# A change to a kernel

A Trainium2 kernel in raw Bass. Each change is traced through the code before it is run; then its result is given, and at the end why.

## The kernel

This version passes the check below. Parts that the changes do not touch are left out, as marked.

~~~python
from contextlib import ExitStack
import concourse.bass as bass
import numpy as np
from concourse import mybir
ALU = mybir.AluOpType
ACT = mybir.ActivationFunctionType
F32 = mybir.dt.float32
BF16 = mybir.dt.bfloat16
I32 = mybir.dt.int32
U8 = mybir.dt.uint8
AX_X = mybir.AxisListType.X
P = 128
BATCH, S, D = 32, 64, 128
TOK = BATCH * S
NT = TOK // P
H, DH = 8, 64
NJ = H // 2
XH, XD = 16, 8
HH = XH // 2
XC = XD + 1
E, F = 8, 256
TOPK = 2
ROW = 132
CAP = TOK + P
JOBS = TOPK * TOK // P + E - 1
SPARE = JOBS - TOPK * TOK // P
SLOTS = E * CAP + SPARE * P
NOWHERE = 1 << 20
LN_EPS = 1e-5
RMS_EPS = float(np.finfo(np.float32).eps)
ROUTER_EPS = 1e-8
CLAMP = 10000.0
FAR = -1e30
C_ID = 0
C_HEAD = C_ID + P
C_BASE = C_HEAD + 8
C_REV = C_BASE + E
C_LANE = C_REV + E
C_EDGE = C_LANE + 1
C_TRI = C_EDGE + NT
C_HALF = C_TRI + E * E
C_SIDE = C_HALF + 2
C_ALL = C_SIDE + 2
# ... lines 44 to 64 left out
def decoder_layer(nc, x, ctx, ctxT, mask, wq, wk, wv, wo, wgate, rms, woutT, scalars,
                  gamma, beta, routerT, guT, downT, consts, bconsts, rows, tail, out):
    slots = nc.dram_tensor("slots", (SLOTS, ROW), F32, kind="Internal").ap()
    results = nc.dram_tensor("results", (TOPK * TOK, D), F32, kind="Internal").ap()
    with ExitStack() as stack:
        def sb(name, shape, dt=F32):
            return stack.enter_context(nc.sbuf_tensor(name, shape, dt))
        def sem(name):
            return stack.enter_context(nc.semaphore(name))
# ... lines 74 to 102 left out
        def two(name, shape, dt=F32):
            t = sb(name, [shape[0], 2] + shape[1:], dt)
            return [t[:, 0], t[:, 1]]
# ... lines 106 to 139 left out
        var2 = two("var2", [P, 2])
        rstd2 = two("rstd2", [P, 2])
# ... lines 142 to 165 left out
        bank = [stack.enter_context(nc.psum_tensor(f"bank{n}", [P, 512], F32)) for n in range(6)]
        wide = stack.enter_context(nc.psum_tensor("wide", [P, 1024], F32))
# ... lines 168 to 188 left out
        t_turned, tT_ready = sem("t_turned"), sem("tT_ready")
# ... lines 190 to 192 left out
        egate_ready, s_done, max_ready, shifted, probs_ready = (
            sem("egate_ready"), sem("s_done"), sem("max_ready"), sem("shifted"), sem("probs_ready"))
# ... lines 195 to 201 left out
        xq_turned, qbd_ready, xs_done, tanh_ready, ex_ready, vcb_ready = (
            sem("xq_turned"), sem("qbd_ready"), sem("xs_done"), sem("tanh_ready"), sem("ex_ready"),
            sem("vcb_ready"))
        ca_done, rden_ready, a_ready, a_turned, aT_ready, x2_done = (
            sem("ca_done"), sem("rden_ready"), sem("a_ready"), sem("a_turned"), sem("aT_ready"),
            sem("x2_done"))
        x2_ready, x2_stat, x2_mean, x2_var, x2_rstd = (
            sem("x2_ready"), sem("x2_stat"), sem("x2_mean"), sem("x2_var"), sem("x2_rstd"))
        res_ready, xhat_ready, xn_ready, xn_turned, xnT_ready, logit_done = (
            sem("res_ready"), sem("xhat_ready"), sem("xn_ready"), sem("xn_turned"),
            sem("xnT_ready"), sem("logit_done"))
        logit_ready, nmax_ready, elog_ready = sem("logit_ready"), sem("nmax_ready"), sem("elog_ready")
        picked = [sem(f"picked{n}") for n in range(PICK_STEPS)]
# ... lines 215 to 255 left out
        def after(eng, semaphore, tile):
            if isinstance(tile, int) and tile < 0:
                return
            eng.wait_ge(semaphore, tile + 1)
        def settle(eng):
            eng.nop(nofuse=True)
        def tiles_loop(eng, step):
            for i in range(-1, 5):
                step(i, i % 2)
            with eng.Fori(2, NT // 2 - 1) as n:
                step(n * 2 + 1, 1)
                step(n * 2 + 2, 0)
            for i in range(NT - 1, NT + 4):
                step(i, i % 2)
        def has(i, lag):
            return not isinstance(i, int) or 0 <= i - lag < NT
        def at(t3, i):
            return t3[:, bass.ds(i, 1), :].rearrange("p a b -> p (a b)")
        def last(t):
            return min(t, NT - 1) if isinstance(t, int) else t
        block = stack.enter_context(nc.Block())
        @block.sync
# ... lines 278 to 288 left out
            def load_ctx(t, p):
                after(sp, vcb_ready, t - 2)
                settle(sp)
                sp.dma_start(ctx_sb[p], ctx[bass.ds(t * P, P), :]).then_inc(l_ctx[p], 16)
                after(sp, xs_done, t - 2)
                settle(sp)
                sp.dma_start(ctxT_sb[p], ctxT[:, bass.ds(t * P, P)]).then_inc(l_ctxT[p], 16)
# ... lines 296 to 310 left out
            def load_job(j, k):
                after(sp, meta_ready, j - RING)
                after(sp, jtanh_ready, j - RING)
                after(sp, g_turned, j - RING)
                settle(sp)
                r = sp.value_load(table[0:1, bass.ds(j, 1)], min_val=0, max_val=SLOTS - P)
                sp.dma_start(g_sb[k][:, :], slots[bass.ds(r, P), :]).then_inc(l_job[k], 16)
# ... lines 318 to 323 left out
                load_job(j, j % RING)
            for k in range(RING):
                sp.wait_ge(y_out[k], 16 * len(range(k, JOBS, RING)))
            y_v = results.rearrange("(c t p) d -> p c t d", p=P, c=TOPK)
            q = NT // 4
            for n in range(4):
                for c in range(TOPK):
                    sp.dma_start(y_all[:, c, n * q:(n + 1) * q, :],
                                 y_v[:, c, n * q:(n + 1) * q, :]).then_inc(l_y[n], 16)
            o_v = out.rearrange("(t p) d -> p t d", p=P)
            for n in range(4):
                sp.wait_ge(sum_step, 2 * n + 2)
                sp.dma_start(o_v[:, n * q:(n + 1) * q, :],
                             res_all[:, n * q:(n + 1) * q, :]).then_inc(stored, 16)
            sp.wait_ge(stored, 64)
        @block.tensor
        def _(pe):
            def mm(o, l, r, start=True, stop=True, **kw):
                return pe.matmul(o, lhsT=l, rhs=r, start=start, stop=stop, **kw)
            def turn_t(t, p):
                after(pe, t_ready, t)
                after(pe, xnT_ready, t - 4)
                if isinstance(t, int) and t in (1, 2, 3):
                    after(pe, egate_ready, t - 1)
                pe.transpose(tr_ps[:, 0:P], t_sb[p], ident).then_inc(t_turned, 1)
            def project_q(t, p):
                after(pe, tT_ready, t)
                for j in range(NJ):
                    ins = mm(qk_ps[:, j, :], wq_sb[:, j * P:(j + 1) * P], tT_sb[p])
                ins.then_inc(q_done, 1)
            def project_k(t, p):
                for j in range(NJ):
                    ins = mm(bank[1][:, j * P:(j + 1) * P], wk_sb[:, j * P:(j + 1) * P], tT_sb[p])
                ins.then_inc(k_done, 1)
            def project_v(t, p):
                for b in range(2):
                    for r in range(2):
                        ins = mm(bank[2][r * 64:(r + 1) * 64, b * 256:(b + 1) * 256],
                                 tT_sb[p][:, b * S:(b + 1) * S], wv_sb[:, r * 256:(r + 1) * 256])
                ins.then_inc(v_done, 1)
            def gates(t, p):
                after(pe, aT_ready, t - 3)
                mm(gate_ps, tT_sb[p], wgate_sb[:, :]).then_inc(gate_done, 1)
            def scores(t, p):
                after(pe, k0_ready, t)
                after(pe, k1_ready, t)
                for j in range(NJ):
                    for b in range(2):
                        mm(bank[3][b * S:(b + 1) * S, j * P:(j + 1) * P],
                           qT_sb[p][:, j, b * S:(b + 1) * S],
                           kbd[p][:, j, b].rearrange("p a k -> p (a k)"), start=(j == 0),
                           stop=False, skip_group_check=True)
                mm(s_ps, ident_b, causal_b.unsqueeze(1).broadcast_to([P, H, S]), start=False,
                   skip_group_check=True).then_inc(s_done, 1)
            def turn_p(t, p):
                after(pe, weighed, t)
                after(pe, qT_ready, last(t + 1))
                pr = probs[p].rearrange("p h k -> p (h k)")
                for j in range(NJ):
                    ins = pe.transpose(qk_ps[:, j, :], pr[:, j * P:(j + 1) * P], ident)
                ins.then_inc(p_turned, 1)
            def attend(t, p):
                after(pe, pT_ready, t)
                for j in range(NJ):
                    for b in range(2):
                        ins = mm(oT_ps[:, j, b * S:(b + 1) * S],
                                 vbd[p][:, b, j].rearrange("p a e -> p (a e)"),
                                 pT_sb[:, j, b * S:(b + 1) * S])
                ins.then_inc(o_done, 1)
            def project_o(t, p):
                after(pe, oT_ready, t)
                after(pe, shifted, last(t + 1))
                for j in range(NJ):
                    ins = mm(bank[3][:, 0:D], oT_sb[:, j, :], wo_sb[:, j, :],
                             start=(j == 0), stop=(j == NJ - 1))
                ins.then_inc(wo_done, 1)
            def turn_xq(t, p):
                after(pe, xq_ready, t)
                pe.transpose(b5[:, 0:P], xq_sb[p], ident).then_inc(xq_turned, 1)
            def cross_scores(t, p):
                after(pe, qbd_ready, t)
                if isinstance(t, int):
                    pe.wait_ge(l_ctxT[p], 16 * (t // 2) + 16)
                else:
                    pe.wait_ge(l_ctxT[p], (t - p) * 8 + 16)
                settle(pe)
                for f in range(2):
                    for b in range(2):
                        ins = mm(wide[b * S:(b + 1) * S, f * 512:(f + 1) * 512],
                                 ctxT_sb[p][f * 64:(f + 1) * 64, b * S:(b + 1) * S],
                                 qbd[f * 64:(f + 1) * 64, :, b * S:(b + 1) * S])
                ins.then_inc(xs_done, 1)
            def cross_attend(t, p):
                after(pe, ex_ready, t)
                after(pe, vcb_ready, t)
                for h in range(XH):
                    ins = mm(b5[(h % 2) * 64:(h % 2) * 64 + 64,
                                (h // 2) * 2 * XC:(h // 2 + 1) * 2 * XC],
                             ex_sb[p][:, h, :], vcb[p][:, h].rearrange("p b c -> p (b c)"))
                ins.then_inc(ca_done, 1)
            def turn_a(t, p):
                after(pe, a_ready, t)
                if isinstance(t, int) and t == 0:
                    after(pe, tT_ready, t + 3)
                after(pe, logit_ready, t - 1)
                settle(pe)
                for b in range(2):
                    ins = pe.transpose(tr_ps[0:64, b * P:(b + 1) * P],
                                       a_sb[p][:, b].rearrange("p h d -> p (h d)"), ident)
                ins.then_inc(a_turned, 1)
            def cross_project(t, p):
                after(pe, aT_ready, t)
                if has(t + 1, 0):
                    after(pe, qbd_ready, t + 1)
                else:
                    after(pe, place_ready, t - 2)
                settle(pe)
                for b in range(2):
                    for r in range(2):
                        ins = mm(b5[b * S:(b + 1) * S, 0:D], aT_sb[p][:, b, r, :],
                                 woutT_sb[:, r, :], start=(r == 0), stop=(r == 1))
                ins.then_inc(x2_done, 1)
            def turn_xn(t, p):
                after(pe, xn_ready, t)
                if has(t + 3, 0):
                    after(pe, egate_ready, t + 3)
                pe.transpose(tr_ps[:, 0:P], xn_sb[p], ident).then_inc(xn_turned, 1)
            def route(t, p):
                if has(t + 4, 0):
                    after(pe, tT_ready, t + 4)
                else:
                    after(pe, xnT_ready, t)
                mm(logit_ps, xnT_sb[p], routerT_sb[:, :]).then_inc(logit_done, 1)
            def rank(t):
                after(pe, both_ready, t)
                for n in range(2):
                    mm(rank_ps[:, n], before_b, both_b[:, n], stop=False)
                    if n == 1:
                        mm(rank_ps[:, n], ones_b, both_b[:, 0], start=False, stop=False)
                    mm(rank_ps[:, n], ones_b, total_b[:, 0], start=False, stop=False)
                    ins = mm(rank_ps[:, n], ones_b, total_b[:, 1], start=False)
                ins.then_inc(rank_done, 2)
            def step(i, p):
                q = 1 - p
                if isinstance(i, int) and i < 0:
                    pe.wait_ge(l_c, 32)
                if isinstance(i, int) and i == 0:
                    pe.wait_ge(weights_ready, 5)
                    pe.wait_ge(zeroed, 1)
                if has(i, 0):
                    project_q(i, p)
                    project_k(i, p)
                if has(i, 2):
                    turn_xq(i - 2, p)
                if has(i, 0):
                    project_v(i, p)
                    gates(i, p)
                if has(i, 3):
                    cross_project(i - 3, q)
                if has(i, 1):
                    turn_p(i - 1, q)
                if has(i, 2):
                    cross_scores(i - 2, p)
                if has(i, 0):
                    scores(i, p)
                if has(i, 3):
                    turn_xn(i - 3, q)
                if has(i, 1):
                    attend(i - 1, q)
                if has(i, -1):
                    turn_t(i + 1, q)
                if has(i, 2):
                    cross_attend(i - 2, p)
                if has(i, 3):
                    route(i - 3, q)
                if has(i, 1):
                    project_o(i - 1, q)
                if has(i, 2):
                    turn_a(i - 2, p)
                if p == 1 and has(i, 4):
                    rank(i - 4)
            tiles_loop(pe, step)
            pe.wait_ge(total_ready, NT)
            pe.wait_ge(place_ready, NT)
            mm(rank_ps[:, 0], ones_b, total_b[:, 0], stop=False)
            mm(rank_ps[:, 0], ones_b, total_b[:, 1], start=False).then_inc(count_done, 1)
            pe.wait_ge(table_step, TABLE_STEPS)
            for c in range(2):
                ins = mm(bank[3][0:1, c * P:(c + 1) * P], jval[:, c:c + 1], ident)
            ins.then_inc(table_done, 1)
            pe.wait_ge(table_ready, 2)
            pe.wait_ge(l_w2, 48)
            def turn_g(j, k, lot):
                after(pe, gT_ready, j - 1)
                pe.wait_ge(l_job[k], lot * 16 + 16)
                pe.transpose(gT_ps, g_sb[k][:, 0:D], ident).then_inc(g_turned, 1)
            def gate_up(j, k, e):
                after(pe, gT_ready, j)
                mm(gu_ps[k][:, :], gT_sb[k][:, :], at(guT_sb, e)).then_inc(gu_done, 1)
            def turn_h(j, k):
                after(pe, hid_ready, j)
                for f in range(2):
                    ins = pe.transpose(hT_ps[k][:, f * P:(f + 1) * P],
                                       hid[k][:, f * P:(f + 1) * P], ident)
                ins.then_inc(h_turned, 1)
            def down(j, k, e):
                after(pe, hT_ready, j)
                after(pe, y_ready, j - 1)
                for f in range(2):
                    ins = mm(y_ps, hT_sb[k][:, f, :],
                             downT_sb[:, bass.ds(e, 1), f, :].rearrange("p a d -> p (a d)"),
                             start=(f == 0), stop=(f == 1))
                ins.then_inc(y_done, 1)
            def expert(j):
                return nc.values_load(
                    table[0:1, bass.ds(j + P, 1)], engines=[mybir.EngineType.PE], min_val=0,
                    max_val=E - 1,
                    skip_runtime_bounds_check_because="made on the chip as min(sum of flags, E - 1)")
            experts = {}
            def job_step(i, k, lot):
# ... lines 544 to 550 left out
                if job(i, -1):
                    turn_g(i + 1, (k + 1) % RING, lot + (1 if k == RING - 1 else 0))
                if job(i, 0):
                    gate_up(i, k % 3, experts[k])
# ... lines 555 to 560 left out
        def _(act):
# ... lines 562 to 565 left out
            def copy(o, i):
                return nc.scalar.activation(o, i, ACT.Copy)
            def turn_t(t, p):
                after(act, t_turned, t)
                copy(tT_sb[p], tr_ps[:, 0:P]).then_inc(tT_ready, 1)
            def evacuate(t, p):
                after(act, q_done, t)
                copy(qT_sb[p], qk_ps).then_inc(qT_ready, 1)
                after(act, k_done, t)
                copy(kbd[p][64:128, :, :, 1], k_ps[64:128]).then_inc(k1_ready, 1)
            def evacuate_v(t, p):
                after(act, v_done, t)
                copy(vbd[p][0:64, :, :, 0], v_ps[0:64]).then_inc(v0_ready, 1)
                copy(vbd[p][64:128, :, :, 1], v_ps[64:128]).then_inc(v1_ready, 1)
                after(act, gate_done, t)
                nc.scalar.activation(egate[p], gate_ps, ACT.Exp, scale=-1.0).then_inc(egate_ready, 1)
            def softmax(t, p):
                after(act, shifted, t)
                nc.scalar.activation(probs[p], probs[p], ACT.Exp).then_inc(probs_ready, 1)
            def turn_p(t):
                after(act, p_turned, t)
                copy(pT_sb[:, :, :], qk_ps).then_inc(pT_ready, 1)
            def turn_o(t):
                after(act, o_done, t)
                copy(oT_sb[:, :, :], oT_ps).then_inc(oT_ready, 1)
            def cross_tanh(t, p):
                after(act, xs_done, t)
                nc.scalar.activation(etanh[:, :], wide[:, :], ACT.Tanh,
                                     scale=xscale[:, 0:1]).then_inc(tanh_ready, 1)
            def cross_exp(t, p):
                after(act, tanh_ready, t)
                nc.scalar.activation(ex_sb[p].rearrange("p h q -> p (h q)"), etanh[:, :], ACT.Exp,
                                     scale=xscale[:, 1:2]).then_inc(ex_ready, 1)
            def turn_a(t, p):
                after(act, a_turned, t)
                copy(aT_sb[p].rearrange("p b r q -> p (b r q)"), tr_ps[0:64, :]).then_inc(aT_ready, 1)
            def turn_xn(t, p):
                after(act, xn_turned, t)
                nc.scalar.activation(xnT_sb[p], tr_ps[:, 0:P], ACT.Identity, bias=vecs[:, 2:3],
                                     scale=vecs[:, 1:2]).then_inc(xnT_ready, 1)
            def router_exp(t, p):
                after(act, nmax_ready, t)
                if p == 0 and not (isinstance(t, int) and t < 2):
                    act.wait_ge(picked[2], t)
                nc.scalar.activation(elog[:, p], logit[:, p], ACT.Exp, bias=nmax[:, p:p + 1],
                                     accum_out=esum[:, p:p + 1]).then_inc(elog_ready, 1)
            def step(i, p):
                q = 1 - p
                if isinstance(i, int) and i < 0:
                    act.wait_ge(l_w, 16 * 13)
                    nc.scalar.activation(xscale[:, 1:2], scal[:, 1:2], ACT.Exp).then_inc(xscale_ready, 1)
                if isinstance(i, int) and i == 0:
                    act.wait_ge(xscale_ready, 2)
                    act.wait_ge(zeroed, 1)
                if has(i, 0):
                    evacuate(i, p)
                    evacuate_v(i, p)
                if has(i, 1):
                    turn_p(i - 1)
                if has(i, 2):
                    cross_tanh(i - 2, p)
                    cross_exp(i - 2, p)
                if has(i, 3):
                    turn_xn(i - 3, q)
                if has(i, 0):
                    softmax(i, p)
                if has(i, 1):
                    turn_o(i - 1)
                if has(i, -1):
                    turn_t(i + 1, q)
                if has(i, 2):
                    turn_a(i - 2, p)
                if has(i, 3):
                    router_exp(i - 3, q)
            tiles_loop(act, step)
            def gate(j, k, kk):
                after(act, gu_done, j)
                nc.scalar.activation(jtanh[k][:, :], gu_ps[k][:, 0:F], ACT.Tanh,
                                     scale=g_sb[kk][:, D:D + 1]).then_inc(jtanh_ready, 1)
            def turn_h(j, k):
                after(act, h_turned, j)
                after(act, y_done, j - 3)
                copy(hT_sb[k][:, :, :].rearrange("p f t -> p (f t)"),
                     hT_ps[k][:, 0:F]).then_inc(hT_ready, 1)
            def turn_g(j, k):
                after(act, g_turned, j)
                after(act, gu_done, j - 3)
                nc.scalar.activation(gT_sb[k][:, :], gT_ps, ACT.Identity, bias=vecs[:, 2:3],
                                     scale=vecs[:, 1:2]).then_inc(gT_ready, 1)
            def job_step(i, k, lot):
                if job(i, -1):
                    turn_g(i + 1, (k + 1) % 3)
                if job(i, 0):
                    gate(i, k % 3, k)
                if job(i, 1):
                    turn_h(i - 1, (k + 2) % 3)
            jobs_loop(act, job_step)
        @block.vector
        def _(dve):
            def aggregate(mv, st, st_ready, mv_ready, t):
                after(dve, st_ready, t)
                settle(dve)
                nc.vector.bn_aggr(mv, st).then_inc(mv_ready, 1)
            def x_stats(t):
                if isinstance(t, int) and t == 0:
                    dve.wait_ge(l_x0, 16)
                if isinstance(t, int) and t == 2:
                    dve.wait_ge(l_x, 16)
                nc.vector.bn_stats(stat[:, :], at(x_all, t)).then_inc(a_stat, 1)
            def x_mean(t, p):
                aggregate(mv_a[p], stat[:, :], a_stat, a_mean, t)
            def x_var(t, p):
                after(dve, a_mean, t)
                nc.vector.tensor_scalar(var_a[p], mv_a[p][:, 1:2], 1.0 + RMS_EPS, RMS_EPS * LN_EPS,
                                        ALU.mult, ALU.add).then_inc(a_var, 1)
            def normalize(t, p):
                after(dve, a_rstd, t)
                after(dve, t_turned, t - 2)
                nc.vector.tensor_scalar(t_sb[p], at(x_all, t), mv_a[p][:, 0:1], rstd_a[p][:, 0:1],
                                        ALU.subtract, ALU.mult).then_inc(t_ready, 1)
            def evacuate(t, p):
                after(dve, k_done, t)
                nc.vector.tensor_copy(kbd[p][0:64, :, :, 0], k_ps[0:64]).then_inc(k0_ready, 1)
            def row_max(t, p):
                after(dve, s_done, t)
                nc.vector.tensor_reduce(rowmax[p], s_ps, AX_X, ALU.max).then_inc(max_ready, 1)
            def shift(t, p):
                after(dve, max_ready, t)
                after(dve, p_turned, t - 2)
                nc.vector.tensor_tensor(probs[p], s_ps, rowmax[p].unsqueeze(2).broadcast_to([P, H, S]),
                                        ALU.subtract).then_inc(shifted, 1)
            def sum_probs(t, p):
                after(dve, probs_ready, t)
                nc.vector.tensor_reduce(den[p], probs[p], AX_X, ALU.add).then_inc(den_ready, 1)
            def factor(t, p):
                after(dve, den_ready, t)
                after(dve, egate_ready, t)
                nc.vector.scalar_tensor_tensor(out=den[p], in0=egate[p], scalar=1.0, in1=den[p],
                                               op0=ALU.add, op1=ALU.mult).then_inc(fac_sum, 1)
            def invert(t, p):
                after(dve, fac_sum, t)
                nc.vector.reciprocal(fac[p], den[p]).then_inc(fac_ready, 1)
            def weigh(t, p):
                after(dve, fac_ready, t)
                nc.vector.tensor_tensor(probs[p], probs[p], fac[p].unsqueeze(2).broadcast_to([P, H, S]),
                                        ALU.mult).then_inc(weighed, 1)
            def residual1(t, p):
                after(dve, wo_done, t)
                nc.vector.tensor_tensor(x1_sb[p], bank[3][:, 0:D], at(x_all, t),
                                        ALU.add).then_inc(x1_ready, 1)
            def take_x1_stats(t, p):
                after(dve, x1_ready, t)
                nc.vector.bn_stats(stat1[:, :], x1_sb[p]).then_inc(x1_stat, 1)
            def take_x1_mean(t, p):
                aggregate(mv1[p], stat1[:, :], x1_stat, x1_mean, t)
            def x1_variance(t, p):
                after(dve, x1_mean, t)
                nc.vector.tensor_scalar(var1[p], mv1[p][:, 1:2], LN_EPS, None,
                                        ALU.add).then_inc(x1_var, 1)
            def cross_query(t, p):
                after(dve, x1_rstd, t)
                after(dve, xq_turned, t - 2)
                nc.vector.tensor_scalar(xq_sb[p], x1_sb[p], mv1[p][:, 0:1], rstd1[p][:, 0:1],
                                        ALU.subtract, ALU.mult).then_inc(xq_ready, 1)
            def spread_query(t, p):
                after(dve, xq_turned, t)
                after(dve, xs_done, t - 1)
                nc.vector.tensor_tensor(
                    qbd[:, :, :], b5[:, 0:P].unsqueeze(1).broadcast_to([P, 8, P]),
                    cst[:, C_HEAD:C_HEAD + 8].unsqueeze(2).broadcast_to([P, 8, P]),
                    ALU.mult).then_inc(qbd_ready, 1)
            def cross_invert(t, p):
                after(dve, ca_done, t)
                nc.vector.reciprocal(rden[:, :, :], ca_ps[:, :, :, XD]).then_inc(rden_ready, 1)
            def cross_weigh(t, p):
                after(dve, rden_ready, t)
                after(dve, a_turned, t - 2)
                for b in range(2):
                    ins = nc.vector.tensor_tensor(
                        a_sb[p][:, b], ca_ps[:, :, b, 0:XD],
                        rden[:, :, b:b + 1].broadcast_to([P, HH, XD]), ALU.mult)
                ins.then_inc(a_ready, 1)
            def residual2(t, p):
                after(dve, x2_done, t)
                after(dve, res_ready, t - 2)
                nc.vector.tensor_tensor(x2_sb[p], b5[:, 0:D], x1_sb[p], ALU.add).then_inc(x2_ready, 1)
            def take_x2_stats(t, p):
                after(dve, x2_ready, t)
                nc.vector.bn_stats(stat2[:, :], x2_sb[p]).then_inc(x2_stat, 1)
            def take_x2_mean(t, p):
                aggregate(mv2[p], stat2[:, :], x2_stat, x2_mean, t)
            def x2_variance(t, p):
                after(dve, x2_mean, t)
                nc.vector.tensor_scalar(var2[p][:, 0:1], mv2[p][:, 1:2], LN_EPS, None, ALU.add)
                nc.vector.tensor_scalar(var2[p][:, 1:2], mv2[p][:, 1:2], 1.0 + LN_EPS,
                                        LN_EPS * LN_EPS, ALU.mult, ALU.add).then_inc(x2_var, 1)
            def norm_x(t, p):
                after(dve, x2_rstd, t)
                after(dve, xn_turned, t - 2)
                after(dve, pay_ready, t - 2)
                nc.vector.tensor_scalar(xn_sb[p], x2_sb[p], mv2[p][:, 0:1], rstd2[p][:, 1:2],
                                        ALU.subtract, ALU.mult).then_inc(xn_ready, 1)
            def norm_xhat(t, p):
                nc.vector.tensor_scalar(xhat[p], x2_sb[p], mv2[p][:, 0:1], rstd2[p][:, 0:1],
                                        ALU.subtract, ALU.mult).then_inc(xhat_ready, 1)
            def clip_logits(t, p):
                after(dve, logit_done, t)
                nc.vector.tensor_scalar(logit[:, p], logit_ps, -CLAMP, CLAMP, ALU.max,
                                        ALU.min).then_inc(logit_ready, 1)
            def max_logit(t, p):
                after(dve, logit_ready, t)
                nc.vector.tensor_reduce(nmax[:, p:p + 1], logit[:, p], AX_X, ALU.max,
                                        negate=True).then_inc(nmax_ready, 1)
            rev2 = rev.unsqueeze(1).broadcast_to([P, 2, E])
            def choose(t, n):
                if n == 0:
                    after(dve, elog_ready, t + 1)
                    ins = nc.vector.tensor_scalar(esum1[:, :], esum[:, :], ROUTER_EPS, None, ALU.add)
                else:
                    after(dve, picked[n - 1], t + 1)
                if n == 1:
                    ins = nc.vector.reciprocal(einv[:, :], esum1[:, :])
                elif n == 2:
                    ins = nc.vector.tensor_tensor(
                        pr0[:, :, :], elog[:, :, :],
                        einv[:, :].unsqueeze(2).broadcast_to([P, 2, E]), ALU.mult)
                elif n == 3:
                    ins = nc.vector.tensor_scalar(pr1[:, :, :], pr0[:, :, :], ROUTER_EPS, 1.0,
                                                  ALU.max, ALU.min)
                elif n == 9:
                    ins = nc.vector.scalar_tensor_tensor(
                        out=pr2[:, :, :], in0=onehot[:, :, 0], scalar=-4.0, in1=pr1[:, :, :],
                        op0=ALU.mult, op1=ALU.add)
                elif n > 0:
                    k, pr = (0, pr1) if n < 9 else (1, pr2)
                    m = n - 4 - 6 * k
                    if m == 0:
                        ins = nc.vector.tensor_reduce(top[:, :, k], pr[:, :, :], AX_X, ALU.max)
                    elif m == 1:
                        ins = nc.vector.tensor_tensor(
                            largest[:, k], pr[:, :, :],
                            top[:, :, k].unsqueeze(2).broadcast_to([P, 2, E]), ALU.is_ge)
                    elif m == 2:
                        ins = nc.vector.tensor_tensor(first[:, k], largest[:, k], rev2, ALU.mult)
                    elif m == 3:
                        ins = nc.vector.tensor_reduce(pick[:, k], first[:, k], AX_X, ALU.max)
                    else:
                        ins = nc.vector.tensor_tensor(
                            onehot[:, :, k], rev2, pick[:, k].unsqueeze(2).broadcast_to([P, 2, E]),
                            ALU.is_equal)
                ins.then_inc(picked[n], 2)
            def chosen(t):
                after(dve, picked[PICK_STEPS - 1], t + 1)
                nc.vector.tensor_tensor(both_b[:, :, :], onehot[:, :, 0], onehot[:, :, 1],
                                        ALU.add).then_inc(both_ready, 2)
                if not (isinstance(t, int) and t < 2):
                    dve.wait_ge(scattered, t * 32)
                nc.vector.tensor_scalar(pay[:, :, :, D], top[:, :, :], 0.5, None, ALU.mult)
                nc.vector.scalar_tensor_tensor(out=pay[:, :, :, D + 1], in0=top[:, :, :],
                                               scalar=0.5, in1=top[:, :, :], op0=ALU.mult,
                                               op1=ALU.mult)
                nc.vector.tensor_copy(pay[:, :, :, D + 2].bitcast(I32), rows_sb[:, bass.ds(t, 2), :])
            def place_rows(t, n):
                if n == 0:
# ... lines 830 to 835 left out
                    nc.vector.tensor_tensor(total_b[:, :, :], total_b[:, :, :], both_b[:, :, :],
                                            ALU.add).then_inc(total_ready, 2)
                elif n == 1:
                    after(dve, place_ready, t + 1)
                    for k in range(TOPK):
                        ins = nc.vector.tensor_tensor(scratch[:, :, k], onehot[:, :, k],
                                                      place[:, :, :], ALU.mult)
                    ins.then_inc(at_place, 2)
                elif n == 2:
                    after(dve, at_place, t + 1)
                    nc.vector.tensor_reduce(slot_f[:, :, :], scratch[:, :, :, :], AX_X,
                                            ALU.add).then_inc(slot_sum, 2)
                else:
                    after(dve, slot_sum, t + 1)
                    nc.vector.tensor_copy(slot_i[:, :], slot_f[:, :, :].rearrange("p t k -> p (t k)")
# ... lines 851 to 856 left out
            def step(i, p):
                q = 1 - p
                if isinstance(i, int) and i == 0:
                    dve.wait_ge(zeroed, 1)
                    dve.wait_ge(l_w, 16 * 13)
# ... lines 862 to 875 left out
                                            ALU.add).then_inc(valid_ready, 1)
                    dve.wait_ge(valid_ready, 1)
                    nc.vector.tensor_tensor(
                        side_ok[:, :, :], valid[:, :].unsqueeze(2).broadcast_to([P, NT, 2]),
                        cst[:, C_SIDE:C_SIDE + 2].unsqueeze(1).broadcast_to([P, NT, 2]),
                        ALU.mult).then_inc(valid_ready, 1)
                pair = p == 1 and has(i, 4)
                def route(*steps):
                    if pair:
                        for n in steps:
                            choose(i - 5, n)
                def place(n):
                    if pair:
                        place_rows(i - 5, n)
                if has(i, 2):
                    cross_query(i - 2, p)
                if has(i, -1):
                    x_stats(i + 1)
                route(0)
                if has(i, -1):
                    x_mean(i + 1, q)
                if has(i, 2):
                    spread_query(i - 2, p)
                route(1)
                if has(i, 0):
                    evacuate(i, p)
                if has(i, -1):
                    x_var(i + 1, q)
                route(2)
                if has(i, 3):
                    residual2(i - 3, q)
                route(3)
                if has(i, 3):
                    take_x2_stats(i - 3, q)
                route(4)
                if has(i, 3):
                    take_x2_mean(i - 3, q)
                route(5)
                if has(i, 3):
                    x2_variance(i - 3, q)
                if has(i, -1):
                    normalize(i + 1, q)
                route(6)
                route(7)
                if has(i, 3):
                    norm_x(i - 3, q)
                if has(i, 0):
                    row_max(i, p)
                route(8)
                route(9)
                if has(i, 0):
                    shift(i, p)
                route(10)
                if has(i, 3):
                    norm_xhat(i - 3, q)
                route(11)
                if has(i, 0):
                    sum_probs(i, p)
                route(12)
                if has(i, 0):
                    factor(i, p)
                route(13)
                if has(i, 3):
                    clip_logits(i - 3, q)
                if has(i, 0):
                    invert(i, p)
                route(14)
                if has(i, 2):
                    cross_invert(i - 2, p)
                if has(i, 3):
                    max_logit(i - 3, q)
                if has(i, 2):
                    cross_weigh(i - 2, p)
                if pair:
                    chosen(i - 5)
                if has(i, 1):
                    residual1(i - 1, q)
                if has(i, 1):
                    take_x1_stats(i - 1, q)
                if has(i, 0):
                    weigh(i, p)
                if has(i, 1):
                    take_x1_mean(i - 1, q)
                place(0)
                if has(i, 1):
                    x1_variance(i - 1, q)
                place(1)
                place(2)
                place(3)
            tiles_loop(dve, step)
            n = [0]
            def chain(ins):
                n[0] += 1
                ins.then_inc(table_step, 1)
                dve.wait_ge(table_step, n[0])
            dve.wait_ge(count_done, 1)
            lane = cst[:, C_LANE:C_LANE + 1]
            chain(nc.vector.tensor_copy(counts[:, :], b5[:, 256:256 + E]))
            chain(nc.vector.tensor_tensor(
                over[:, :, :], counts[:, :].unsqueeze(2).broadcast_to([P, E, NT]),
                cst[:, C_EDGE:C_EDGE + NT].unsqueeze(1).broadcast_to([P, E, NT]), ALU.is_gt))
            chain(nc.vector.tensor_reduce(tiles[:, :], over[:, :, :], AX_X, ALU.add))
# ... lines 978 to 996 left out
            def gate(j, k):
                after(dve, jtanh_ready, j)
                nc.vector.scalar_tensor_tensor(out=jtanh[k][:, :], in0=jtanh[k][:, :], scalar=1.0,
                                               in1=gu_ps[k][:, 0:F], op0=ALU.add,
                                               op1=ALU.mult).then_inc(gated, 1)
                after(dve, gated, j)
                after(dve, h_turned, j - 3)
                nc.vector.tensor_tensor(hid[k][:, :], jtanh[k][:, :], gu_ps[k][:, F:2 * F],
                                        ALU.mult).then_inc(hid_ready, 1)
            def keep_meta(j, k):
                after(dve, g_turned, j)
                nc.vector.tensor_copy(meta[k][:, :], g_sb[k][:, D + 1:D + 3]).then_inc(meta_ready, 1)
            def scale(j, k, lot):
                after(dve, y_done, j)
                after(dve, meta_ready, j)
                if not (isinstance(j, int) and j < RING):
                    dve.wait_ge(y_out[k], lot * 16)
                nc.vector.tensor_scalar(y_sb[k][:, :], y_ps, meta[k][:, 0:1], None,
                                        ALU.mult).then_inc(y_ready, 1)
            def job_step(i, k, lot):
                if job(i, 0):
                    if not (isinstance(i, int) and i < RING):
                        dve.wait_ge(y_out[k], lot * 16)
                    keep_meta(i, k)
                    gate(i, k % 3)
                if job(i, 2):
                    scale(i - 2, (k - 2) % RING, lot - (1 if k < 2 else 0))
            jobs_loop(dve, job_step)
            q4 = NT // 4
# ... lines 1026 to 1034 left out
        def _(pool):
            def power(dst, src, semaphore):
                nc.gpsimd.tensor_tensor(dst, src, half[:, 0:dst.shape[1]], ALU.pow).then_inc(semaphore, 1)
            def values(t, p):
                if isinstance(t, int):
                    pool.wait_ge(l_ctx[p], 16 * (t // 2) + 16)
                else:
                    pool.wait_ge(l_ctx[p], (t - p) * 8 + 16)
                after(pool, ca_done, t - 2)
                ok = at(side_ok, t).unsqueeze(1)
                nc.gpsimd.tensor_tensor(
                    vcb[p][:, :, :, 0:XD],
                    ctx_sb[p].rearrange("p (h d) -> p h d", h=XH).unsqueeze(2).broadcast_to([P, XH, 2, XD]),
                    ok.unsqueeze(3).broadcast_to([P, XH, 2, XD]), ALU.mult)
                ins = nc.gpsimd.tensor_copy(vcb[p][:, :, :, XD], ok.broadcast_to([P, XH, 2]))
                ins.then_inc(vcb_ready, 1)
            def step(i, p):
                q = 1 - p
                if isinstance(i, int) and i < 0:
                    pool.wait_ge(l_c, 32)
                if isinstance(i, int) and i == 1:
                    pool.wait_ge(zeroed, 1)
                    pool.wait_ge(valid_ready, 2)
                if has(i, 3):
                    after(pool, x2_var, i - 3)
                    power(rstd2[q], var2[q], x2_rstd)
                if has(i, -1):
                    after(pool, a_var, i + 1)
                    power(rstd_a[q], var_a[q], a_rstd)
                if has(i, 3):
                    after(pool, xhat_ready, i - 3)
                    settle(pool)
                    nc.gpsimd.tensor_tensor(at(res_all, i - 3), x2_sb[q], xhat[q],
                                            ALU.add).then_inc(res_ready, 1)
                if p == 0 and has(i, 3):
                    after(pool, xn_ready, i - 3)
                    if not (isinstance(i, int) and i - 4 < 2):
                        pool.wait_ge(scattered, (i - 4) * 32)
                    settle(pool)
                    for n in range(2):
                        nc.gpsimd.tensor_copy(
                            pay[:, n, :, 0:D],
                            xn_sb[n].unsqueeze(1).broadcast_to([P, TOPK, D])).then_inc(pay_ready, 1)
                if has(i, 1):
                    values(i - 1, q)
                    after(pool, x1_var, i - 1)
                    power(rstd1[q], var1[q], x1_rstd)
                if p == 1 and has(i, 4):
                    after(pool, slot_ready, i - 4)
                    after(pool, pay_ready, i - 4)
                    settle(pool)
                    for n in range(2):
                        for k in range(TOPK):
                            c = n * TOPK + k
                            nc.gpsimd.indirect_dma_start(
                                slots, bass.IndirectOffsetOnAxis(slot_i[:, c:c + 1], 0),
                                pay[:, n, k, :], None, bounds_check=SLOTS - 1,
                                oob_is_err=False).then_inc(scattered, 16)
            tiles_loop(pool, step)
            def job_step(i, k, lot):
                if job(i, 2):
                    kk = (k - 2) % RING
                    after(pool, y_ready, i - 2)
                    settle(pool)
                    nc.gpsimd.indirect_dma_start(
                        results, bass.IndirectOffsetOnAxis(meta[kk][:, 1:2].bitcast(I32), 0),
                        y_sb[kk][:, :], None, bounds_check=TOPK * TOK - 1,
                        oob_is_err=False).then_inc(y_out[kk], 16)
            jobs_loop(pool, job_step)
PICK_STEPS = 15
TABLE_STEPS = 12
RING = 6
def job(i, lag):
    return not isinstance(i, int) or 0 <= i - lag < JOBS
def jobs_loop(eng, step):
    for i in range(-1, RING):
        step(i, i % RING, i // RING)
    with eng.Fori(1, (JOBS - 1) // RING) as lot:
        for k in range(RING):
            step(lot * RING + k, k, lot)
    for i in range((JOBS - 1) // RING * RING, JOBS + 2):
        step(i, i % RING, i // RING)
def kernel(**inputs):
# ... lines 1118 to 1147 left out
    for name, value in arrays.items():
        value = np.ascontiguousarray(value)
        feed[f"in_{name}"] = value
        args.append(nc.dram_tensor(f"in_{name}", value.shape, mybir.dt.from_np(value.dtype),
                                   kind="ExternalInput").ap())
    args.append(nc.dram_tensor("out_y", (TOK, D), F32, kind="ExternalOutput").ap())
# ... lines 1154 to 1157 left out
~~~

## The check

Each version is built for the chip and then run in the instruction-level simulator with its race detector on. The run must end, and the outputs must be finite and agree with the reference within bounds. A version can fail by a data race, a semaphore race, a deadlock, NaN or inf, wrong values, a read of memory that it has not written, or a refusal by the build. The simulator fills memory that was never written with NaN and refuses most reads of bytes that still belong to an earlier tile. The race detector takes semaphore waits and drains, with what follows from them, as order. Queue order serves between TensorE's matmuls and transposes, except in the row-tile case below; on another engine it does not order a compute instruction's write after an earlier compute instruction's read, whatever the distance. It also counts as data races, when nothing orders them, two engines on one PSUM bank and 32-partition quadrant, reads included; two matmuls from different row tiles of one tiling mode into one bank and quadrant; and two Pool instructions in which different Q7 cores both read or both write the same 16 partitions, the cores being counted from each operand's start partition. A wait on an engine's compute instruction covers its earlier compute instructions. Most reads of SBUF or PSUM bytes last written under another tensor's name are refused, padding included.

## Change 1, to the kernel above

~~~diff
--- before.py
+++ after.py
@@ -342,9 +342,7 @@
                 return pe.matmul(o, lhsT=l, rhs=r, start=start, stop=stop, **kw)
             def turn_t(t, p):
                 after(pe, t_ready, t)
-                after(pe, xnT_ready, t - 4)
-                if isinstance(t, int) and t in (1, 2, 3):
-                    after(pe, egate_ready, t - 1)
+                after(pe, egate_ready, t - 1)
                 pe.transpose(tr_ps[:, 0:P], t_sb[p], ident).then_inc(t_turned, 1)
             def project_q(t, p):
                 after(pe, tT_ready, t)
@@ -414,6 +412,7 @@
                                  qbd[f * 64:(f + 1) * 64, :, b * S:(b + 1) * S])
                 ins.then_inc(xs_done, 1)
             def cross_attend(t, p):
+                after(pe, x2_ready, t - 1)
                 after(pe, ex_ready, t)
                 after(pe, vcb_ready, t)
                 for h in range(XH):
@@ -433,9 +432,7 @@
                 ins.then_inc(a_turned, 1)
             def cross_project(t, p):
                 after(pe, aT_ready, t)
-                if has(t + 1, 0):
-                    after(pe, qbd_ready, t + 1)
-                else:
+                if not has(t + 1, 0):
                     after(pe, place_ready, t - 2)
                 settle(pe)
                 for b in range(2):
@@ -445,14 +442,15 @@
                 ins.then_inc(x2_done, 1)
             def turn_xn(t, p):
                 after(pe, xn_ready, t)
-                if has(t + 3, 0):
+                if has(t + 4, 0):
+                    after(pe, tT_ready, t + 4)
+                elif has(t + 3, 0):
                     after(pe, egate_ready, t + 3)
+                else:
+                    after(pe, aT_ready, t)
                 pe.transpose(tr_ps[:, 0:P], xn_sb[p], ident).then_inc(xn_turned, 1)
             def route(t, p):
-                if has(t + 4, 0):
-                    after(pe, tT_ready, t + 4)
-                else:
-                    after(pe, xnT_ready, t)
+                after(pe, xnT_ready, t)
                 mm(logit_ps, xnT_sb[p], routerT_sb[:, :]).then_inc(logit_done, 1)
             def rank(t):
                 after(pe, both_ready, t)
@@ -473,21 +471,19 @@
                 if has(i, 0):
                     project_q(i, p)
                     project_k(i, p)
+                    project_v(i, p)
                 if has(i, 2):
                     turn_xq(i - 2, p)
                 if has(i, 0):
-                    project_v(i, p)
                     gates(i, p)
-                if has(i, 3):
-                    cross_project(i - 3, q)
                 if has(i, 1):
                     turn_p(i - 1, q)
+                if has(i, 0):
+                    scores(i, p)
                 if has(i, 2):
                     cross_scores(i - 2, p)
-                if has(i, 0):
-                    scores(i, p)
-                if has(i, 3):
-                    turn_xn(i - 3, q)
+                if has(i, 3):
+                    cross_project(i - 3, q)
                 if has(i, 1):
                     attend(i - 1, q)
                 if has(i, -1):
@@ -495,9 +491,11 @@
                 if has(i, 2):
                     cross_attend(i - 2, p)
                 if has(i, 3):
-                    route(i - 3, q)
+                    turn_xn(i - 3, q)
                 if has(i, 1):
                     project_o(i - 1, q)
+                if has(i, 3):
+                    route(i - 3, q)
                 if has(i, 2):
                     turn_a(i - 2, p)
                 if p == 1 and has(i, 4):
@@ -622,17 +620,17 @@
                     evacuate_v(i, p)
                 if has(i, 1):
                     turn_p(i - 1)
+                if has(i, 0):
+                    softmax(i, p)
                 if has(i, 2):
                     cross_tanh(i - 2, p)
                     cross_exp(i - 2, p)
-                if has(i, 3):
-                    turn_xn(i - 3, q)
-                if has(i, 0):
-                    softmax(i, p)
                 if has(i, 1):
                     turn_o(i - 1)
                 if has(i, -1):
                     turn_t(i + 1, q)
+                if has(i, 3):
+                    turn_xn(i - 3, q)
                 if has(i, 2):
                     turn_a(i - 2, p)
                 if has(i, 3):
@@ -894,66 +892,66 @@
                 route(0)
                 if has(i, -1):
                     x_mean(i + 1, q)
-                if has(i, 2):
-                    spread_query(i - 2, p)
                 route(1)
                 if has(i, 0):
                     evacuate(i, p)
                 if has(i, -1):
                     x_var(i + 1, q)
                 route(2)
-                if has(i, 3):
-                    residual2(i - 3, q)
+                if has(i, 2):
+                    spread_query(i - 2, p)
                 route(3)
-                if has(i, 3):
-                    take_x2_stats(i - 3, q)
+                if has(i, 0):
+                    row_max(i, p)
                 route(4)
-                if has(i, 3):
-                    take_x2_mean(i - 3, q)
                 route(5)
-                if has(i, 3):
-                    x2_variance(i - 3, q)
+                if has(i, 0):
+                    shift(i, p)
                 if has(i, -1):
                     normalize(i + 1, q)
                 route(6)
-                route(7)
-                if has(i, 3):
-                    norm_x(i - 3, q)
-                if has(i, 0):
-                    row_max(i, p)
-                route(8)
-                route(9)
-                if has(i, 0):
-                    shift(i, p)
-                route(10)
-                if has(i, 3):
-                    norm_xhat(i - 3, q)
-                route(11)
                 if has(i, 0):
                     sum_probs(i, p)
-                route(12)
+                route(7)
+                if has(i, 3):
+                    residual2(i - 3, q)
                 if has(i, 0):
                     factor(i, p)
-                route(13)
-                if has(i, 3):
-                    clip_logits(i - 3, q)
+                route(8)
+                if has(i, 3):
+                    take_x2_stats(i - 3, q)
                 if has(i, 0):
                     invert(i, p)
+                route(9)
+                if has(i, 3):
+                    take_x2_mean(i - 3, q)
+                route(10)
+                if has(i, 3):
+                    x2_variance(i - 3, q)
+                if has(i, 0):
+                    weigh(i, p)
+                route(11)
+                route(12)
+                if has(i, 3):
+                    norm_x(i - 3, q)
+                route(13)
+                if has(i, 3):
+                    norm_xhat(i - 3, q)
                 route(14)
                 if has(i, 2):
                     cross_invert(i - 2, p)
-                if has(i, 3):
-                    max_logit(i - 3, q)
+                if pair:
+                    chosen(i - 5)
                 if has(i, 2):
                     cross_weigh(i - 2, p)
-                if pair:
-                    chosen(i - 5)
+                if has(i, 3):
+                    clip_logits(i - 3, q)
                 if has(i, 1):
                     residual1(i - 1, q)
+                if has(i, 3):
+                    max_logit(i - 3, q)
                 if has(i, 1):
                     take_x1_stats(i - 1, q)
-                if has(i, 0):
-                    weigh(i, p)
                 if has(i, 1):
                     take_x1_mean(i - 1, q)
                 place(0)
@@ -1055,12 +1053,12 @@
                 if isinstance(i, int) and i == 1:
                     pool.wait_ge(zeroed, 1)
                     pool.wait_ge(valid_ready, 2)
-                if has(i, 3):
-                    after(pool, x2_var, i - 3)
-                    power(rstd2[q], var2[q], x2_rstd)
                 if has(i, -1):
                     after(pool, a_var, i + 1)
                     power(rstd_a[q], var_a[q], a_rstd)
+                if has(i, 3):
+                    after(pool, x2_var, i - 3)
+                    power(rstd2[q], var2[q], x2_rstd)
                 if has(i, 3):
                     after(pool, xhat_ready, i - 3)
                     settle(pool)
~~~

### Trace

1. Hunks in order.
 - PE `turn_t`: drops `xnT_ready` t-4 and the 1..3 special case; waits `egate_ready` t-1 always (`tr_ps`).
 - PE `cross_attend`: adds `x2_ready` t-1 (`b5`).
 - PE `cross_project`: drops `qbd_ready` t+1; keeps `place_ready` t-2 for the last tile.
 - PE `turn_xn`: now waits `tT_ready` t+4, `egate_ready` t+3, or `aT_ready` t.
 - PE `route`: waits `xnT_ready` t only.
 - PE step order: q, k, v(i), turn_xq(i-2), gates(i), turn_p(i-1), scores(i), cross_scores(i-2), cross_project(i-3), attend(i-1), turn_t(i+1), cross_attend(i-2), turn_xn(i-3), project_o(i-1), route(i-3), turn_a(i-2), rank(i-4).
 - ACT: softmax(i) moves before the tanh/exp pair; turn_xn(i-3) moves after turn_t(i+1).
 - DVE: the large reorder; `chosen` now precedes `cross_weigh`.
 - Pool: `rstd_a` is raised before `rstd2`.

2. The bank aliases (`tr_ps`, `gate_ps`, `logit_ps`, `oT_ps`) are in left-out lines. The waits suggest that the first three share a bank; the worst case is assumed. The slice `b5[:, 256:256 + E]` places the rank counts in `b5`.

3. Do the transposes, gates and logits collide in one shared bank?
 - Writers in step i are gates(i), turn_t(i+1), turn_xn(i-3), route(i-3), turn_a(i-2).
 - gates(i) waits `aT_ready` i-3, and turn_a(i-3) had waited `logit_ready` i-4, so both ACT and DVE readers are finished.
 - turn_t(i+1) waits `egate_ready` i, the read of gates(i).
 - turn_xn(i-3) waits `tT_ready` i+1.
 - route waits `xnT_ready` i-3, and turn_a waits `logit_ready` i-3.
 - Each writer therefore waits for the preceding reader.

4. Edges of that chain.
 - Step 2: turn_a(0) has no logit, but waits `tT_ready` t+3 = 3, the transpose of that step.
 - Step 15: no turn_t(16); turn_xn(12) has `has(16,0)` false and `has(15,0)` true, so it waits `egate_ready` 15.
 - Steps 16, 17, 18: turn_xn(13, 14, 15) wait `aT_ready` 13, 14, 15, the previous step's last ACT reader; the clip before it was covered by turn_a.
 - The dynamic loop runs n = 2..6, i = 5..14, so i+1 is at most 15 and `tT_ready` t+4 is always reached.
 - gates(1) and gates(2) follow project_q's `tT_ready`. Closed.

5. `b5`: is a DVE read still open when PE writes?
 - turn_xq(i-2) follows cross_attend(i-3), which waited `x2_ready` i-4, and turn_a(i-3), which waited `a_ready` i-3. Its own `xq_ready` comes from step i of DVE, after step i-1's place(0).
 - cross_project(i-3) lost its `qbd_ready` wait, but cross_scores(i-2), now in front of it, does `after(pe, qbd_ready, t)` with t = i-2: the same value.
 - cross_attend(i-2) would overwrite what residual2(i-3) reads; the new `after(pe, x2_ready, t - 1)` closes that.
 - Step 18: cross_project(15) has no cross_scores; it waits `aT_ready` 15 and `place_ready` for 13. The rank of step 17 covers tiles 12 and 13.

6. `chosen` now raises `both_ready` before `cross_weigh` reads `ca_ps`. Can rank write `b5` meanwhile? On PE, turn_a(i-2) stands before rank(i-4) and waits `a_ready` i-2, which is cross_weigh's last instruction. At steps 18 and up no cross_weigh exists. In step 19 rank(15) waits `both_ready` from DVE's step 19, after residual2(15) of step 18. No gap here.

7. Remaining banks.
 - Bank 3: project_o(i-1) waits `shifted` i; scores(i+1) waits `k0_ready` i+1, which DVE gives after residual1(i-1).
 - `qk_ps`: turn_p waits `qT_ready` i; project_q(i+1) follows attend's `pT_ready`.
 - Bank 2: project_v(i) follows turn_t(i), which waited `egate_ready` i-1, an ACT instruction after both v copies.
 - `oT_ps`, whether in bank 1 or 2: attend follows scores' k waits and `pT_ready`, which ACT raises after evacuate_v(i). project_o waited `oT_ready` before the next step.
 - `wide`: cross_scores follows cross_attend(i-3)'s `ex_ready`.
 - Row tiles: cross_scores' two f halves go to different banks; cross_project's operands both begin at partition 0.

8. Does the new order deadlock? Follow a middle step, i = 7.
 - DVE: cross_query(5), then evacuate(7) after `k_done`; spread(5) needs `xq_turned` 5, before scores on PE. row_max(7) needs scores(7), whose k waits are met.
 - shift(7) frees ACT softmax(7). normalize(8) needs `a_rstd` 8, Pool's first action now.
 - residual2(4) needs cross_project(4), whose only blockers are qbd 5 and `aT_ready` 4 of step 6.
 - PE then passes attend(6), turn_t(8), and cross_attend(5) once x2 of 4 and ex of 5 exist; ACT reaches tanh after softmax(7).
 - x2_variance(4), Pool `rstd2`, norm_x(4), turn_xn(4): ACT turn_o(6) and turn_t(8) have their PE sources earlier.
 - DVE cross_invert(5) needs `ca_done` 5, already issued. clip(4) needs route(4), behind project_o(6), which needs only `oT_ready` and `shifted`. residual1(6) then has `wo_done`; turn_a(5) has both its inputs.
 - The pair's choose(2,·) uses `elog_ready` of tiles 2 and 3, made by step 6. ACT router_exp(4) waits `picked[2]` >= 4, reached at route(2). No cycle.

9. Pool counts: step 8 waits `scattered` >= 4*32 = 128; scatters at steps 5 and 7 give 64 each. norm_x(5) in step 8 waits `pay_ready` 4; step 6 has raised it to 4. Met.

10. Write after read, not ordered by the queue.
 - `logit`/`nmax`: clip(t) waits `logit_done`; route waited `xnT_ready` t, an ACT instruction after router_exp(t-1), and so after t-2.
 - `x1_sb[q]`: residual2(i-3) reads, residual1(i-1) writes; take_x2_stats waits `x2_ready` between.
 - `rden`: cross_invert(t) follows `ca_done`, and PE had waited `a_ready` t-1.
 - `etanh`: `xs_done` t follows PE's `ex_ready` t-1.
 - `egate[p]`: PE's turn_p(i-2) waited `weighed` before gates(i).
 - `fac[p]`: shift(t) waits `p_turned` t-2.
 - `stat2`, `mv2`, `xhat`: `x2_mean` and `res_ready` waits stand between.
 - `rstd2`: Pool's `x2_var` wait covers DVE's earlier norms. Each is ordered.

11. Semaphores: every increment keeps its engine and count. `x2_ready` gains a PE waiter only. The left-out `place_rows` lines and final table chain are unseen, but their calls keep their place. No operand or shape is new.

12. Weighing: no fault was found. The riskiest change is cross_attend and cross_project sharing `b5` with DVE readers, closed by `after(pe, x2_ready, t - 1)` and by cross_scores' `qbd_ready` wait; next is the early `both_ready`, closed by turn_a's `a_ready`. The forecast is a pass, with doubt left for the unseen bank aliases.

Verdict before the run: it passes the check (chance of passing: 88 in 100).

### Result

The version passed the check.

## Why change 1 passed

A near version deadlocked:

~~~text
DeadlockException: Deadlock detected!
simulate(): machine quiescent with 19 timeline(s) still parked — deadlock:
  core 0 I-2064: parked on SemWait { wait: SyncWait { sync_type: semaphore, id: 118, ant_name: Some("t_turned"), wait_mode: sem_ge_imm, wait_value: Some(5), wait_reg: None }, receive_overhead_ns: 8 }
  core 0 I-2520: parked on SemWait { wait: SyncWait { sync_type: semaphore, id: 116, ant_name: Some("a_rstd"), wait_mode: sem_ge_imm, wait_value: Some(5), wait_reg: None }, receive_overhead_ns: 11 }
[cut]
~~~

From that version to this one:

~~~diff
--- before.py
+++ after.py
@@ -1054,10 +1054,10 @@
                     pool.wait_ge(zeroed, 1)
                     pool.wait_ge(valid_ready, 2)
-                if has(i, 3):
-                    after(pool, x2_var, i - 3)
-                    power(rstd2[q], var2[q], x2_rstd)
                 if has(i, -1):
                     after(pool, a_var, i + 1)
                     power(rstd_a[q], var_a[q], a_rstd)
+                if has(i, 3):
+                    after(pool, x2_var, i - 3)
+                    power(rstd2[q], var2[q], x2_rstd)
                 if has(i, 3):
                     after(pool, xhat_ready, i - 3)
~~~

The tightest place is the pair of Pool powers. The change moves DVE's `x2_variance(i - 3, q)` behind `normalize(i + 1, q)`. Pool must therefore give `a_rstd` for tile i+1 before it waits for `x2_var` of tile i-3. It does: `power(rstd_a[q], var_a[q], a_rstd)` now comes first and needs only `a_var`, which DVE raises before `normalize`.

The near version kept the `x2_var` wait first. At i = 3, the first step where `has(i, 3)` holds, Pool waits for `x2_var` of tile 0. DVE raises it only after `normalize(4)`, which waits for `a_rstd` at 5. Pool raises that only after its own wait: a cycle.

The message fits. `a_rstd` with wait_value 5 is DVE's `normalize(4)`. `t_turned` with wait_value 5 is ACT's `turn_t(4)`, downstream of it. Pool's own parked wait is not among the printed lines, so its part is read from the code.

The earlier kernel had Pool's old order safely, because DVE ran `x2_variance` before `normalize`. The deciding rule comes from the code: each engine's waits block the later instructions in its stream. That agrees with the Trainium skill's architecture page, where each engine has its own instruction stream and synchronizes through semaphores.

The trace in hindsight. The forecast was right. Step 8 decided it: "normalize(8) needs `a_rstd` 8, Pool's first action now". It did not spell out the cycle that Pool's old order would make, and step 12 ranked `b5` above it.

Step 8 is false in "whose only blockers are qbd 5 and `aT_ready` 4": `cross_scores(5)`, queued ahead, also waits for `l_ctxT`. That load needs `xs_done` of tile 3, raised in step 5, so no cycle follows.

Step 2 assumed the left-out bank aliases, and step 7's operand start in `cross_project` rests on unprinted shapes. The result settles these doubts for the simulator's check only; a chip run is not run.

To carry over. When one engine's work for two pipeline tiles is reordered, check that every engine feeding it waits and signals in a compatible order, starting at the first step where both tiles exist.
